# A change to a kernel

A Trainium2 kernel in raw Bass. Each change is traced through the code before it is run; then its result is given, and at the end why.

## The inputs

From the reference program:

~~~python
kernel_name = 'mk_decoder_preln_d1_seqx_r8_63ef2a'
~~~

The reference program's inputs, by name, type and shape:

~~~text
x: float32 [16, 256, 128]
ctx_1024: float32 [16, 64, 128]
mask_1x1xSxS2_ik0: int32 [1, 1, 256, 64]
L0_attn_ln_g: float32 [128]
L0_attn_ln_b: float32 [128]
L0_attn_W_in: float32 [512, 128]
L0_attn_W_x: float32 [96, 256]
L0_attn_W_dt: float32 [256, 64]
L0_attn_b_dt: float32 [256]
L0_attn_W_out: float32 [128, 256]
L0_attn_conv_w: float32 [256, 1, 4]
L0_attn_conv_b: float32 [256]
L0_attn_A_log: float32 [256, 16]
L0_attn_D_param: float32 [256]
L0_attn_alpha: float32 [1]
L0_xattn_w_q: float32 [128, 128]
L0_xattn_b_q: float32 [128]
L0_xattn_w_k: float32 [128, 128]
L0_xattn_b_k: float32 [128]
L0_xattn_w_v: float32 [128, 128]
L0_xattn_b_v: float32 [128]
L0_xattn_w_o: float32 [128, 128]
L0_xattn_b_o: float32 [128]
L0_ffn_W1: float32 [8, 128, 512]
L0_ffn_b1: float32 [8, 512]
L0_ffn_W2: float32 [8, 512, 128]
L0_ffn_b2: float32 [8, 128]
L0_ffn_Wg: float32 [128, 8]
L0_ffn_bg: float32 [8]
~~~

## The kernel

This version passes the check below. Parts that the changes do not touch are left out, as marked.

~~~python
import concourse.bass as bass
from concourse import mybir
from contextlib import ExitStack
ALU = mybir.AluOpType
ACT = mybir.ActivationFunctionType
BF16 = mybir.dt.bfloat16
F32 = mybir.dt.float32
I32 = mybir.dt.int32
U32 = mybir.dt.uint32
AX = mybir.AxisListType
P = 128
BATCH, SEQ, D = 16, 256, 128
DI, NST, DTR, TAPS = 256, 16, 64, 4
# ... lines 14 to 19 left out
DT = DI // P
# ... lines 21 to 65 left out
def decoder(nc, x, ctx_in, mask, ln_g, ln_b, W_in, W_x, W_dt, b_dt, W_out, conv_w, conv_b, A_log, D_param,
            alpha, w_q, b_q, w_k, b_k, w_v, b_v, w_o, b_o, W1, b1, W2, b2, Wg, bg,
            c_ident, c_center, c_mean, c_pick, c_pickmax, c_blk, c_iota, out):
    with ExitStack() as es:
# ... lines 70 to 75 left out
        ident = sb("ident", [P, P])
# ... lines 77 to 119 left out
        bo = sb("bo", [P, 1])
# ... lines 121 to 174 left out
        onesb = sb("onesb", [P, P], BF16)
        tri = sb("tri", [P, P], BF16)
# ... lines 177 to 236 left out
        T = [ps("T0", [P, 512]), ps("T1", [P, 512])]
# ... lines 238 to 252 left out
        s_tr = sem("s_tr")
        s_tc = sem("s_tc")
        s_pre = sem("s_pre")
# ... lines 256 to 301 left out
        s_k = sem("s_k")
        s_kp = sem("s_kp")
        s_kv = sem("s_kv")
# ... lines 305 to 350 left out
        loads = [
# ... lines 352 to 357 left out
            (bo[:, :], b_o.rearrange("(p o) -> p o", o=1)), (bv[:, :], b_v.rearrange("(p o) -> p o", o=1)),
# ... lines 359 to 370 left out
        NTURN = len(turns)
        SCALED = DT * TAPS // 4 + 2 + DT
        MIXER = DT * TAPS // 4 + 2 + DT
        NPRE = 1 + DT * TAPS + 8
# ... lines 375 to 400 left out
        def _(sp):
# ... lines 402 to 440 left out
            sp.dma_start(ident[:, :], c_ident).then_inc(s_id, 16)
# ... lines 442 to 459 left out
            for r in range(ROUNDS):
# ... lines 461 to 468 left out
                if r == 0:
                    sp.wait_ge(s_tc, NTURN - 2)
# ... lines 471 to 562 left out
        def _(pe):
            def mm(o, l, r_, start=True, stop=True, **kw):
                return pe.matmul(o, l, r_, start=start, stop=stop, **kw)
            def turn_x(r):
# ... lines 567 to 569 left out
                for t in range(NTT):
                    m = pe.transpose(M[1][:, t * P:(t + 1) * P], xin[:, t, :], ident[:, :])
# ... lines 572 to 580 left out
            def conv(r, d):
                pe.wait_ge(Aa.sem, Aa.at("h0", r))
                if r == 0:
                    pe.wait_ge(Hv.sem, Hv.at("dt", 0))
                if d == 1 and r >= 3:
                    pe.wait_ge(Fv.sem, Fv.at("lg", r - 3))
                for k in range(TAPS):
                    m = mm(M[d][:, late_half(r)], winT[:, d * TAPS + k, :], hpad[:, 0 if r else 1:, k:k + SEQ], start=k == 0, stop=k == TAPS - 1)
                m.then_inc(Ap.sem, 1)
# ... lines 590 to 596 left out
            def first_steps():
                pe.wait_ge(s_tc, MIXER - 2)
# ... lines 599 to 606 left out
            def gate_in(r):
                for d in range(DT):
                    pe.wait_ge(Aa.sem, Aa.at(f"xh{d}", r))
                    mm(M[d], winT[:, DT * TAPS + d, :], hpad[:, :, TAPS - 1:TAPS - 1 + SEQ]).then_inc(Ap.sem, 1)
            def x_proj(r):
                pe.wait_ge(Aa.sem, Aa.at("sr0", r))
                for d in range(DT):
                    m = mm(M[0][0:DTR + 1 + 2 * NST, late_half(r)], wxT[:, d, :], xh[:, r % 2, d, late_half(r)], start=d == 0, stop=d == DT - 1)
                m.then_inc(Ap.sem, 1)
            def direct(r, b):
                for d in range(DT):
                    mm(Y[:, d, :], diagD[:, d, :], xh[:, r % 2, d, b * SEQ:(b + 1) * SEQ], start=False, stop=False, skip_group_check=True)
            def steps_in(r):
                pe.wait_ge(Aa.sem, Aa.at("xd", r))
                for d in range(DT):
                    m = mm(M[d][:, late_half(r)], wdtT[:, d, :], dtr[:, late_half(r)])
                m.then_inc(Ap.sem, 1)
            def sum_states(r, k):
                b, c, d = step_of(k)
                if c == 0 and d == 0 and (b or r):
                    pe.wait_ge(s_gy, r * NB + b)
                pe.wait_ge(s_fd, r * STEPS + k + 1)
                for i in range(NC // 2):
                    m = mm(Y[:, d, :], ident[:, :], prod[:, k % RING, i, :], start=c == 0 and d == 0 and i == 0,
                           stop=c == NST // NC - 1 and i == NC // 2 - 1, skip_group_check=True)
                m.then_inc(s_ns, 1)
            def mixer_out(r):
                pe.wait_ge(s_xres, r + 1)
                mm(T[0][:, :], ident[:, :], xres[:, r % 2, :], stop=False)
                pe.wait_ge(s_gy, NB * (r + 1))
                for d in range(DT):
                    m = mm(T[0][:, :], woutT[:, d, :], gy[:, d, :], start=False, stop=d == DT - 1)
                m.then_inc(s_wo, 1)
# ... lines 640 to 646 stand in the diff
                    m = pe.transpose(T[n][:, t * P:(t + 1) * P], cin[:, 4 * n + t, :], ident[:, :])
                m.then_inc(s_ct, 1)
            def keys_values(r):
                pe.wait_ge(s_c2, r + 1)
                if r:
                    pe.wait_ge(Ta.sem, Ta.at("x2", r - 1))
                mm(T[1][:, 0:P], attT[:, 1, :], cT[:, r, :])
                for b in range(NB):
                    m = mm(T[1][:, (b + 1) * P:(b + 2) * P], cT2[:, b, :, :], attT[:, 2, :])
                m.then_inc(Tp.sem, 1)
            def att_center(r):
                pe.wait_ge(s_x1, r + 1)
                mm(T[0][:, :], center[:, :], x1T[:, r % 2, :]).then_inc(Tp.sem, 1)
            def att_variance(r):
                pe.wait_ge(Ta.sem, Ta.at("sq", r))
                pe.wait_ge(Ta.sem, Ta.at("V", r))
                mm(T[1][:, :], mean[:, :], sqt[:, :]).then_inc(Tp.sem, 1)
            def queries(r):
                pe.wait_ge(Tv.sem, Tv.at("xq", r))
                mm(T[1][:, :], attT[:, 0, :], xq[:, :]).then_inc(Tp.sem, 1)
            def scores(r, i):
                b, t = divmod(i, QT)
                if i == 0:
                    pe.wait_ge(s_kb, r + 1)
                for w in range(2):
                    for h in range(2):
                        if w == 0 and i:
                            pe.wait_ge(Tv.sem, Tv.at(f"mx{i - 1}{'ab'[h]}", r))
                        elif w == 0 and h == 0:
                            pe.wait_ge(Ta.sem, Ta.at("q", r))
                        rows = slice(64 * h, 64 * h + 64)
                        mm(T[h][:, w * SEQ:(w + 1) * SEQ], qT[rows, 1 - w, b, t * P:(t + 1) * P], Kbd[rows, 1 - w, b, :, :],
                           start=w == 0, stop=False, skip_group_check=True)
                for h in range(2):
                    mm(T[h][:, :], identb[:, :], mbias[:, t, :].unsqueeze(1).to_broadcast([P, 8, KEYS]), start=False, skip_group_check=True).then_inc(Tp.sem, 1)
            def turn_max(r):
                pe.wait_ge(Tv.sem, Tv.at("mx3b", r))
                for i in range(NB * QT):
                    m = pe.transpose(T[0][:, i * P:(i + 1) * P], mx[:, i, :], ident[:, :])
# ... lines 686 to 709 left out
            def att_out(r):
                pe.wait_ge(Tv.sem, Tv.at("n", r))
                for t in range(NTT):
                    to, tok = T[1][:, t * P:(t + 1) * P], slice(t * P, (t + 1) * P)
                    mm(to, oT[:, tok], attT[:, 3, :], stop=False)
                    m = mm(to, x1T[:, r % 2, tok], ident[:, :], start=False)
                m.then_inc(Tp.sem, 1)
            def scores_e(r):
                pe.wait_ge(Tv.sem, Tv.at("n", r))
                if r == 0:
                    pe.wait_ge(s_k, 3)
# ... lines 721 to 729 left out
            def places(r):
# ... lines 731 to 735 left out
                for c in range(2):
                    flat = hot[:, c, :, :].rearrange("p t e -> p (t e)")
                    for n in range(NTT + 1):
                        m = mm(Counts[part_of(r)], onesb[:, :] if n else tri[:, :],
                               flat[:, (NTT - n) * EXPERTS:(2 * NTT + 1 - n) * EXPERTS], start=n == 0 and c == 0, stop=n == NTT and c == 1)
                m.then_inc(Fp.sem, 1)
            def routing_constants(k):
                if k == 2:
                    pe.wait_ge(s_kv, 1)
                    mm(T[1][:, 0:EXPERTS + 1], att_nat[:, 3, :], cwg[:, :])
                    mm(T[1][:, P:P + 1], center[:, :], bo[:, :]).then_inc(s_kp, 1)
            def slot(r, k):
                ln, nxt = ahead(r)
# ... lines 749 to 762 left out
                if nxt and k == (1 if r else 6):
                    conv(r + 1, 0)
# ... lines 765 to 776 left out
                if nxt:
                    if k == (5 if r else 6):
                        conv(r + 1, 1)
# ... lines 780 to 786 left out
                if prev and not nxt and k == 5:
# ... lines 788 to 827 left out
                        keys_values(r - 1)
                        att_center(r - 1)
                    if k == 7:
                        att_variance(r - 1)
                    if k == 8:
                        queries(r - 1)
                    if 10 <= k < 14:
                        scores(r - 1, k - 10)
                    if k == 14:
                        turn_max(r - 1)
                if tail and k == 11:
                    places(r - 2)
                if prev and k >= 14:
                    scores_t(r - 1, 0, k - 14)
            pe.wait_ge(s_id, 16)
            turn_x(0)
            pe.wait_ge(s_first, FIRST)
            center_x(0)
            variance_x(0)
            pe.wait_ge(s_pre, 1 + DT * TAPS)
            def turn_weights(first, last):
                for i in range(first, last):
                    src, _, rows, cols = turns[i]
                    if 2 <= i < 4:
                        pe.wait_ge(s_tw, i - 1)
                    elif i >= 4:
                        pe.wait_ge(s_tc, i - 3)
                    for n in range(src.shape[1]):
                        m = pe.transpose(T[i % 2][0:cols, n * rows:(n + 1) * rows], src[:, n, :], ident[0:rows, 0:rows])
                    m.then_inc(s_tr, 1)
            turn_weights(0, 2)
            pe.wait_ge(s_mix, 16 * len(mixer_loads))
            turn_weights(2, MIXER)
# ... lines 861 to 867 stand in the diff
            def turn_mask():
                pe.wait_ge(s_k, 3)
                pe.wait_ge(s_cT, 2)
                for t in range(QT):
# ... lines 872 to 880 stand in the diff
                if k == 2:
                    steps_in(0)
                if k == 3:
                    turn_x(1)
                    center_x(1)
                if k == 4:
                    variance_x(1)
            def sums(r, k):
                if k >= LAG and r < ROUNDS:
                    sum_states(r, k - LAG)
                elif k < LAG and 1 <= r <= ROUNDS:
                    sum_states(r - 1, k - LAG + STEPS)
            def body(r, k):
                if r < ROUNDS - 1 or k < STEPS - RING + 1:
                    sums(r, k)
                slot(r, k)
            rounds(body)
            sum_states(ROUNDS - 1, STEPS - RING - 1)
            lasts(drain, 0, BEFORE)
            free = {}
            for r in range(SPLIT, ROUNDS):
                free[group_of(r + 2, 4) + 3] = Fv.at("lg", r)
                free[group_of(r + 2, 11) + 3] = Fv.at("pos", r)
            def tile_in(j):
                pe.wait_ge(s_nm, j + 1)
                if j == 0:
                    pe.wait_ge(Fv.sem, Fv.at("pos", SPLIT - 1))
                if j == 2:
                    pe.wait_ge(s_gy, NB * ROUNDS)
                if j > 2:
                    pe.wait_ge(s_xg, j)
                if j in free:
                    pe.wait_ge(Fv.sem, free[j])
                for i in range(GT):
                    m = pe.transpose(Turned[min(j, 2)][:, i * P:(i + 1) * P], xl[:, j % 2, i, :], ident[:, :])
# ... lines 916 to 966 left out
        def _(act):
# ... lines 968 to 993 left out
            def mixer_out(r):
# ... lines 995 to 997 left out
                A(x1T[:, r % 2, :], T[0][:, :], ACT.Identity, bias=bo[:, 0:1]).then_inc(s_x1, 1)
# ... lines 999 to 1012 left out
            def silus(r, between=False):
                for d in range(DT):
                    act.wait_ge(Ap.sem, Ap.at(f"cv{d}", r))
                    A(xh[:, r % 2, d, late_half(r)], M[d][:, late_half(r)], ACT.Silu, bias=convb[:, d:d + 1]).then_inc(Aa.sem, 1)
                for d in range(DT):
                    if between:
                        key_half(r - 2, d)
                    act.wait_ge(Ap.sem, Ap.at(f"rs{d}", r))
                    A(sres[:, r % 2, d, :], M[d], ACT.Silu).then_inc(Aa.sem, 1)
                act.preload_act_table_set(EXP_LN)
            def copy_xd(r):
                act.wait_ge(Ap.sem, Ap.at("wx", r))
                if r:
                    act.wait_ge(s_bcs, 16 * (r + 1))
                A(xdb[:, late_half(r)], M[0][0:DTR + 1 + 2 * NST, late_half(r)], ACT.Identity, bias=oner[:, 0:1]).then_inc(Aa.sem, 1)
            def log_part(r):
                act.wait_ge(Ap.sem, Ap.at("dt", r))
                if r:
                    act.wait_ge(Av.sem, Av.at("dt", r - 1))
                part = soft[:, :, late_half(r)]
                A(part, Mb[:, :, late_half(r)], ACT.Abs).then_inc(Aa.sem, 1)
                act.wait_ge(Aa.sem, Aa.at("az", r))
                A(part, part, ACT.Exp, scale=-1.0).then_inc(Aa.sem, 1)
                act.wait_ge(Aa.sem, Aa.at("ea", r))
                A(part, part, ACT.Ln, bias=onec[:, 0:1]).then_inc(Aa.sem, 1)
# ... lines 1038 to 1099 left out
            def key_half(r, w):
                if w == 0:
# ... lines 1102 to 1104 left out
                    else:
                        act.wait_ge(s_pre, NPRE + 12)
# ... lines 1107 to 1117 left out
                        rows = slice(64 * h + 32 * (1 - w), 64 * h + 32 * (2 - w))
                        m = A(qT[rows, w, :, :].rearrange("p b s -> p (b s)"), T[0][rows, :], ACT.Copy)
                m.then_inc(Ta.sem, 1)
            def exps(r, b, g):
                act.wait_ge(Tp.sem, Tp.at(f"st{b}{g}", r))
                for h in range(2):
                    hp = TRIO[g][h][0]
                    m = A(E[:, b, hp:hp + 3:2, :], T[h][:, :].rearrange("p (i s) -> p i s", i=2), ACT.Exp)
                m.then_inc(Ta.sem, 1)
            def weight_sums(r):
                act.wait_ge(Tp.sem, Tp.at("o", r))
                A(rden[:, :], T[1][:, :], ACT.Ln).then_inc(Ta.sem, 1)
                act.wait_ge(Ta.sem, Ta.at("ld", r))
                A(rden[:, :], rden[:, :], ACT.Exp, scale=-1.0).then_inc(Ta.sem, 1)
            def spreads(r):
                act.wait_ge(Ta.sem, Ta.at("x2", r))
                act.wait_ge(Fv.sem, Fv.at("nm", r))
                for t in range(NTT):
                    if t or r:
                        act.wait_ge(s_sq, r * NTT + t)
                    A(sqs[:, :], x2o[:, t, 0:D], ACT.Square, bias=x2o[:, t, NM:NM + 1], accum_out=x2o[:, t, RS:RS + 1]).then_inc(s_sq, 1)
                act.wait_ge(s_sq, (r + 1) * NTT)
                A(x2o[:, :, RS], x2o[:, :, RS], ACT.Ln, bias=epsc[:, 0:1], scale=1.0 / D).then_inc(Fa.sem, 1)
                act.wait_ge(Fa.sem, Fa.at("ln", r))
                A(x2o[:, :, RS], x2o[:, :, RS], ACT.Exp, scale=-0.5).then_inc(Fa.sem, 1)
            def expert_exps(r):
                act.wait_ge(Fv.sem, Fv.at("mn", r))
                act.wait_ge(Fg.sem, Fg.at("nl", r))
                if r:
                    act.wait_ge(Fv.sem, Fv.at(f"i{NTT - 1}", r - 1))
                for t in range(NTT):
                    at = r * NTT + t
                    m = A(pr[:, t, :], nl[:, t, :], ACT.Exp, bias=lmin[:, t:t + 1], scale=-1.0, accum_out=lsum[:, at:at + 1])
# ... lines 1151 to 1160 stand in the diff
                    square_x(1)
                if k == 4:
                    inverse_roots_x(1)
            def slot(r, k):
                ln, nxt = ahead(r)
                prev, tail = behind(r)
                if r == 0:
                    first_round(k)
                    if k in (4, 5):
                        copy_contexts(k - 4)
                    if k == 9:
                        copy_mask()
# ... lines 1173 to 1179 stand in the diff
                if prev and k == 3:
                    twice_contexts(r - 1)
                if tail and k == 4:
                    att_out(r - 2)
                if prev:
                    if k == 4:
                        mixer_out(r - 1)
                    if k == 5:
                        if tail:
                            spreads(r - 2)
                        copy_kv(r - 1)
                        att_square(r - 1)
                if k == 6:
                    copy_xh(r, 1)
                if prev and k == 6:
                    if not nxt:
                        key_blocks(r - 1)
                    att_inverse_root(r - 1)
                if k == 6:
                    decays(r, 10)
                if tail and k == 6:
                    expert_exps(r - 2)
                if nxt and k == (6 if r else 7):
                    silus(r + 1, bool(r))
                if nxt and k == (7 if r else 8):
                    copy_xd(r + 1)
                if prev and k == 8:
                    queries(r - 1)
                if nxt and k == (8 if r else 9):
                    log_part(r + 1)
                if ln and k == 13:
                    copy_x(r + 2)
# ... lines 1212 to 1216 left out
                if nxt and k == 14:
# ... lines 1218 to 1244 left out
                    if k == 9:
                        queries(r - 1)
                    if k == 7:
                        key_blocks(r - 1)
                    if k == 14:
                        copy_max(r - 1)
                    if k >= 14:
                        exps(r - 1, 0, k - 14)
            act.wait_ge(s_pre, 1)
            act.wait_ge(s_first, FIRST)
            copy_x(0)
            square_x(0)
            inverse_roots_x(0)
            act.wait_ge(s_mix, 16 * len(mixer_loads))
            def copy_weights(first, last):
                for i in range(first, last):
                    src, dst, rows, cols = turns[i]
                    act.wait_ge(s_tr, i + 1)
                    v = T[i % 2][0:cols, 0:src.shape[1] * rows].rearrange("p (n c) -> p n c", c=rows)
                    if i == SCALED:
                        A(dst, v, ACT.Copy, scale=alph[:, 0:1]).then_inc(s_tc, 1)
                    elif isinstance(dst, int):
                        A(wxT[:, dst, 0:DTR], v[:, 0, 0:DTR], ACT.Copy)
                        A(wxT[:, dst, DTR + 1:], v[:, 0, DTR:], ACT.Copy).then_inc(s_tc, 1)
                    else:
                        A(dst, v, ACT.Copy).then_inc(s_tc, 1)
            copy_weights(2, 4)
            scan_input(0)
            copy_weights(4, MIXER)
            A(Aneg[:, :, :], alog[:, :, :], ACT.Exp).then_inc(s_prea, 1)
            first_half()
            copy_xh(0, 0)
# ... lines 1277 to 1284 stand in the diff
                    decays(*divmod(g, STEPS))
                slot(r, k)
            rounds(body)
            lasts(drain, 0, BEFORE)
            def tile_in(j):
                act.wait_ge(s_tt, j + 1)
                if j >= 2:
                    act.wait_ge(s_ub, j - 1)
                A(xg[:, j % 2, :], Turned[min(j, 2)], ACT.Copy).then_inc(s_xg, 1)
            def tile_relu(j):
                act.wait_ge(s_ua, j + 1)
                if j >= 2:
                    act.wait_ge(s_dn, j - 1)
                for i in range(HC // 2):
                    A(hid[:, j % 2, i, :], Up[j % 2][0][:, i, :], ACT.Relu, bias=b1r[:, j % RINGS, i:i + 1]).then_inc(s_ra, 1)
            def scaled(i, c, h):
                a, b = PIECES[i]
                act.wait_ge(s_e[i][c], 16)
                for t in range(a, b):
                    k, at = divmod((t - a) * D, 512)
                    A(Scaled[h + k][:, at:at + D], ys[c][:, t, :], ACT.Copy, scale=wt[:, c, t:t + 1]).then_inc(s_scl, 1)
            tile_in(0)
            tile_in(1)
            for j in range(GROUPS):
                a, b = slots_of(j)
                tile_relu(j)
                if j + 2 < GROUPS:
                    tile_in(j + 2)
                lasts(drain, a, b + 1)
                if j == SOME[0] - 2:
                    act.wait_ge(s_wt, 2)
                    A(wt[:, 1, :], wt[:, 1, :], ACT.Exp).then_inc(s_wt, 1)
                if j == FINAL_AT:
# ... lines 1318 to 1335 left out
        def _(pool):
            TT = pool.tensor_tensor
            def residual(r):
# ... lines 1339 to 1341 left out
                TT(xres[:, r % 2, :], xT[:, :], xn[:, :], ALU.add).then_inc(s_xres, 1)
            def times_c(r, k):
# ... lines 1344 to 1349 left out
                TT(prod[:, k % RING, :, :], hst[:, k % RING, :, :], BC[:, (k // 2) % BCR, 1, :, :], ALU.mult).then_inc(s_pd, 1)
            def fold(r, k):
                pool.wait_ge(s_pd, r * STEPS + k + 1)
                TT(prod[:, k % RING, 0:NC // 2, :], prod[:, k % RING, 0:NC // 2, :], prod[:, k % RING, NC // 2:NC, :], ALU.add).then_inc(s_fd, 1)
            wide = [P, NTT, EXPERTS]
            def scaled_logits(r):
# ... lines 1356 to 1359 left out
                TT(lg[:, :, :], lg[:, :, :], x2o[:, :, RS:RS + 1].to_broadcast(wide), ALU.mult).then_inc(Fg.sem, 1)
                pool.wait_ge(Fg.sem, Fg.at("ml", r))
                TT(nl[:, :, :], bgn[:, :].unsqueeze(1).to_broadcast(wide), lg[:, :, :], ALU.subtract).then_inc(Fg.sem, 1)
# ... lines 1363 to 1366 left out
            def picks(r):
                pool.wait_ge(Fv.sem, Fv.at(f"i{NTT - 1}", r))
                TT(gaps[:, r * NTT:(r + 1) * NTT], top[:, :, 1], top[:, :, 0], ALU.subtract).then_inc(Fg.sem, 1)
# ... lines 1370 to 1384 left out
            def slot(r, k):
                ln, nxt = ahead(r)
# ... lines 1387 to 1392 left out
                if nxt and k == 8:
# ... lines 1394 to 1423 left out
            pool.tensor_scalar(bgn[:, :], bgs[:, :], -1.0, None, ALU.mult).then_inc(s_bg, 1)
            pool.wait_ge(s_bg, 1)
            for d in range(DT):
                pool.tensor_scalar(diagD[:, d, :], ident[:, :], dpar[:, d:d + 1], None, ALU.mult).then_inc(s_dg, 1)
# ... lines 1428 to 1452 left out
                        pool.wait_ge(s_yh, GT * (j - HALVED) + i + 1)
                    at = back[:, j % RINGS, i:i + 1]
                    pool.indirect_dma_start(out=y2d[:, :], out_offset=bass.IndirectOffsetOnAxis(ap=at, axis=0),
                                            in_=yr[:, j % YR, i, :], in_offset=None, bounds_check=2 * ROWS - 1,
                                            oob_is_err=False).then_inc(s_y[j % YR], 16)
            for j in range(GROUPS):
                a, b = slots_of(j)
                if j:
                    tile_back(j - 1)
                lasts(drain, a, b + 1)
                for n in range(2 * NTT):
                    if j == group_of(ROUNDS, STEPS - 3) + n // 2:
                        scatter(ROUNDS - 2, n)
                    if j == group_of(ROUNDS + 1, 12):
                        scatter(ROUNDS - 1, n)
            tile_back(GROUPS - 1)
        @block.vector
        def _(v):
            v.memset(Vg[:, :, :, :], 0.0)
            v.memset(ones[:, :, :], 0.0).then_inc(s_pres, 1)
            v.wait_ge(s_pres, 1)
            for i in range(2):
                for h in range(2):
                    v.memset(ones[64 * h:64 * h + 64, i, (2 * i + h) * HD:(2 * i + h + 1) * HD], 1.0)
            v.memset(wxT[:, :, DTR:DTR + 1], 0.0)
            v.memset(oner[:, :], 0.0).then_inc(s_pres, 1)
            v.wait_ge(s_pres, 2)
            v.memset(oner[DTR:DTR + 1, :], 1.0)
            v.memset(hpad[:, :, 0:TAPS - 1], 0.0)
            v.memset(dA[:, :, :, 0:1], 0.0)
            v.memset(mx[:, :, :], 0.0)
            v.memset(epsc[:, 0:1], EPS)
# ... lines 1485 to 1490 stand in the diff
            def normed(r):
                v.wait_ge(Aa.sem, Aa.at("rs", r))
                v.tensor_tensor(xn[:, :], M[0], rstd[:, :], ALU.mult).then_inc(Av.sem, 1)
            def normed_input(r):
                v.wait_ge(Aa.sem, Aa.at("rs2", r))
                v.scalar_tensor_tensor(xn2[:, :], M[0], lng[:, 0:1], sq[:, :], ALU.mult, ALU.mult).then_inc(Av.sem, 1)
            def steps(r):
                v.wait_ge(Aa.sem, Aa.at("L", r))
                part = late_half(r)
                v.scalar_tensor_tensor(dtm[:, r % 2, :, part], Mb[:, :, part], 0.0, soft[:, :, part], ALU.max, ALU.add).then_inc(Av.sem, 1)
            def first_steps():
                v.wait_ge(Ha.sem, Ha.at("L", 0))
                half = slice(0, SEQ)
                v.scalar_tensor_tensor(dtm[:, 0, :, half], Mb[:, :, half], 0.0, soft[:, :, half], ALU.max, ALU.add).then_inc(Hv.sem, 1)
            def steps_x(r, b):
                if r or b:
                    v.wait_ge(Av.sem, Av.at("dt", r))
                else:
                    v.wait_ge(Hv.sem, Hv.at("dt", 0))
                v.wait_ge(s_xc, r * NB + b + 1)
                half = slice(b * SEQ, (b + 1) * SEQ)
                v.tensor_tensor(DTX[:, :, :], dtm[:, r % 2, :, half], DTX[:, :, :], ALU.mult).then_inc(s_dx, 1)
            def inputs(r, k):
                b, c, d = step_of(k)
                if r >= 2 and k == soon(r, 10) + 1:
                    v.wait_ge(Fv.sem, Fv.at("hot", r - 2))
                if r >= 2 and k == 13:
                    v.wait_ge(Fv.sem, Fv.at("ch", r - 2))
                if r == 0 and k == 0:
                    v.wait_ge(s_b0, 16)
                elif d == 0:
                    v.wait_ge(s_bc[(k // 2) % BCR], 16 * (r * (CHUNKS // BCR) + k // 2 // BCR + 1))
# ... lines 1523 to 1526 left out
                v.tensor_tensor(U, BC[:, (k // 2) % BCR, 0, :, :], DTX[:, d, :].unsqueeze(1).to_broadcast([P, NC, SEQ]),
                                ALU.mult).then_inc(s_u, 1)
            def scan(r, k):
# ... lines 1530 to 1534 left out
                v.tensor_tensor_scan(hst[:, k % RING].rearrange("p n s -> p (n s)"), dA[:, k % RING].rearrange("p n s -> p (n s)"),
                                     U.rearrange("p n s -> p (n s)"), 0.0, ALU.mult, ALU.add).then_inc(s_sc, 1)
            def gate(r, b):
# ... lines 1538 to 1541 left out
                v.tensor_tensor(gy[:, :, half], Y[:, :, :], sres[:, r % 2, :, half], ALU.mult).then_inc(s_gy, 1)
            def att_normed(r):
                v.wait_ge(Ta.sem, Ta.at("rs", r))
                v.scalar_tensor_tensor(xq[:, :], T[0][:, :], ncbo[:, 0:1], rstdt[:, :], ALU.add, ALU.mult).then_inc(Tv.sem, 1)
# ... lines 1546 to 1550 left out
            def normalise(r):
# ... lines 1552 to 1554 left out
                v.tensor_tensor(oT[:, :], T[0][:, :], rden[:, :], ALU.mult).then_inc(Tv.sem, 1)
# ... lines 1556 to 1583 left out
                if r + 2 < ROUNDS:
                    v.wait_ge(s_sc, (r + 2) * STEPS + soon(r + 2, 10) + 1)
                v.tensor_copy(Picked[part_of(r)], topi[:, :, 0:2].rearrange("p t c -> p c t")).then_inc(Fv.sem, 1)
                v.wait_ge(Fv.sem, Fv.at("pk", r))
                every = iota[:, :].unsqueeze(1).unsqueeze(1).to_broadcast([P, 2, NTT, EXPERTS])
                v.tensor_tensor(hot[:, :, NTT:2 * NTT, :], Picked[part_of(r)].unsqueeze(3).to_broadcast([P, 2, NTT, EXPERTS]), every,
                                ALU.is_equal).then_inc(Fv.sem, 1)
            tabled = [0]
            tabled_in = [Rp[:, k, :, :].rearrange("p n s -> p (n s)") for k in range(2)]
            def then(ins):
                tabled[0] += 1
                ins.then_inc(s_t, 1)
                v.wait_ge(s_t, tabled[0])
            def places(r):
                v.wait_ge(Fp.sem, Fp.at("pf", r))
                if r + 2 < ROUNDS:
                    v.wait_ge(s_sc, (r + 2) * STEPS + 13)
                got = Counts[part_of(r)].rearrange("p (t e) -> p t e", e=EXPERTS)
                placed = Placed[part_of(r)]
                from_ = base[:, 1 - r % 2, :] if r else first[:, :]
                v.tensor_tensor(placed, got, from_.unsqueeze(1).to_broadcast([P, NTT + 1, EXPERTS]), ALU.add).then_inc(Fv.sem, 1)
                v.wait_ge(Fv.sem, Fv.at("pos", r))
                v.tensor_copy(base[:, r % 2, :], placed[:, NTT, :]).then_inc(Fv.sem, 1)
                v.tensor_tensor(chosen[:, :, :, :], hot[:, :, NTT:2 * NTT, :], placed[:, 0:NTT, :].unsqueeze(1).to_broadcast([P, 2, NTT, EXPERTS]),
                                ALU.mult).then_inc(Fv.sem, 1)
                v.wait_ge(Fv.sem, Fv.at("ch", r))
                if r == SPLIT - 1:
                    then(v.tensor_tensor(Full, placed[:, NTT, :], first[:, :], ALU.subtract))
                if r:
                    v.wait_ge(Fg.sem, Fg.at("sl", r - 1))
                v.tensor_reduce(slotf[:, :, :], chosen[:, :, :, :], AX.X, ALU.add).then_inc(Fv.sem, 1)
            def middle(r, k):
                ln, nxt = ahead(r)
# ... lines 1617 to 1625 stand in the diff
                        logits(r - 2)
                if k == 11 and r < ROUNDS:
                    gate(r, 0)
                if nxt and k == 12:
                    steps(r + 1)
                if prev and k == 13:
                    maxima(r - 1, 2)
            def slot(r, k):
                ln, nxt = ahead(r)
                prev, tail = behind(r)
                if r == 0 and k in (1, 4):
                    routing_constants(k)
                if r == 0 and k == 0:
                    attention_scale()
                if prev and k == 2:
                    gate(r - 1, 1)
                if tail and k == 3:
                    normalise(r - 2)
                if prev and k == 9:
                    att_normed(r - 1)
                if tail and k == soon(r, 10):
                    select(r - 2)
                if prev:
                    if k in (11, 12):
                        maxima(r - 1, k - 11)
                    if k == 13:
                        maxima(r - 1, 3)
                if tail and k == 12:
                    places(r - 2)
                if k == 7:
                    steps_x(r, 1)
                    if tail:
                        least(r - 2)
                if nxt and k == 15:
# ... lines 1660 to 1678 left out
                    if k == 8:
                        att_normed(r - 1)
                    if 10 <= k < 14:
                        maxima(r - 1, k - 10)
            v.wait_ge(s_first, FIRST)
            v.wait_ge(s_tap, 16 * len(tap_loads))
            for d in range(DT):
                for k in range(TAPS):
                    v.tensor_scalar(win_tap[:, d * TAPS + k, :], win_nat[:, d, :], convw[:, d, k:k + 1], None, ALU.mult).then_inc(s_pre, 1)
            for i in range(2):
                v.wait_ge(s_tr, i + 1)
                v.tensor_copy(winT[:, i * TAPS:(i + 1) * TAPS, :], T[i][:, :].rearrange("p (n c) -> p n c", c=P)).then_inc(s_tw, 1)
            normed(0)
            normed_input(0)
            v.wait_ge(s_w, WALL)
            n = 1 + DT * TAPS
            def nxt_(ins):
                nonlocal n
                n += 1
                ins.then_inc(s_pre, 1)
                v.wait_ge(s_pre, n)
            nxt_(v.tensor_copy(identb[:, :], ident[:, :]))
            for h in range(2):
                half = slice(64 * h, 64 * h + 64)
                nxt_(v.tensor_copy(twice[half, :, :], ident[half, half].unsqueeze(1).to_broadcast([64, 2, KEYS])))
            v.wait_ge(s_prea, 1)
            nxt_(v.tensor_scalar(Aneg[:, :, :], Aneg[:, :, :], -1.0, None, ALU.mult))
            nxt_(v.tensor_scalar(keep[:, :, :], mask_i[:, :, :], 0.0, None, ALU.not_equal))
            nxt_(v.tensor_scalar(mbias[:, :, :], keep[:, :, :], -MASKED, MASKED, ALU.mult, ALU.add))
            for t in range(QT):
                nxt_(v.tensor_copy(mbias2[:, t, :, :], mbias[:, t, :].unsqueeze(1).to_broadcast([P, 2, KEYS])))
            assert n == NPRE
# ... lines 1711 to 1718 stand in the diff
                nxt_(v.tensor_scalar(qscale[:, :], parity[:, :], float(HD) ** -0.5, None, ALU.mult))
                nxt_(v.tensor_scalar(qbias[:, :], qscale[:, :], bq[:, 0:1], None, ALU.mult))
                for w in range(2):
                    o = (1 - w) * GW
                    nxt_(v.tensor_scalar(kscale[:, w, :], blk4[:, :], parity[:, w:w + 1], None, ALU.mult))
                    nxt_(v.tensor_tensor(kshift[:, w, :], ident[:, o:o + HP // 2], ident[:, 64 + o:64 + o + HP // 2], ALU.add))
# ... lines 1725 to 1737 stand in the diff
                    v.wait_ge(s_k, 3)
            def body(r, k):
                inputs(r, k)
                middle(r, k)
                scan(r, k)
                slot(r, k)
            rounds(body)
            def whole_groups(to, have, over, total, started):
                test, least = (ALU.is_gt, 0) if started else (ALU.is_ge, 1)
                each = [P, EXPERTS, MOST]
                then(v.tensor_tensor(over, have.unsqueeze(2).to_broadcast(each),
                                     rows[:, least:least + MOST].unsqueeze(1).to_broadcast(each), test))
                then(v.tensor_reduce(total, over, AX.X, ALU.add))
                then(v.tensor_scalar(to, total, float(GROUP), None, ALU.mult))
            def taken(i, parts):
                q = parts * EXPERTS
                lo, hi, _ = STAGES[i]
                then(v.memset(cut[:, 0:1], float(lo * GROUP)))
                then(v.tensor_scalar(cut[:, 1:q + 1], ends[:, 0:q], float(hi * GROUP), None, ALU.min))
                then(v.tensor_tensor(count[:, 0:q], cut[:, 1:q + 1], cut[:, 0:q], ALU.subtract))
                for a in range(parts):
                    then(v.tensor_tensor(bounds[:, 0, :], bounds[:, 0, :], count[:, a * EXPERTS:(a + 1) * EXPERTS], ALU.add))
            def first_table():
                hi = STAGES[0][1]
                wide = [P, hi, EXPERTS]
                over = tabled_in[0][:, P:P + EXPERTS * MOST].rearrange("p (e g) -> p e g", e=EXPERTS)
                held, total, closes = (tabled_in[1][:, k * EXPERTS:(k + 1) * EXPERTS] for k in range(3))
                begins, found = tabled_in[0][:, 0:hi], tabled_in[0][:, 32:32 + hi]
                hops = jump[:, 0:EXPERTS]
                pa, ps_ = (tabled_in[k][:, P:P + hi * EXPERTS].rearrange("p (g e) -> p g e", e=EXPERTS) for k in range(2))
                v.wait_ge(s_sc, ROUNDS * STEPS)
                whole_groups(held, Full, over, total, False)
                then(v.tensor_scalar(hops, held, -1.0, float(ROWS), ALU.mult, ALU.add))
                then(v.tensor_tensor_scan(closes, onesb[:, 0:EXPERTS], held, 0.0, ALU.mult, ALU.add))
                then(v.tensor_tensor(pa, rows[:, 0:hi].unsqueeze(2).to_broadcast(wide), closes.unsqueeze(1).to_broadcast(wide), ALU.is_ge))
                then(v.tensor_tensor(ps_, pa, hops.unsqueeze(1).to_broadcast(wide), ALU.mult))
                then(v.tensor_reduce(begins, ps_, AX.X, ALU.add))
                then(v.tensor_tensor(table[:, 0, 0:hi], begins, rows[:, 0:hi], ALU.add))
                then(v.tensor_reduce(found, pa, AX.X, ALU.add))
# ... lines 1777 to 1782 left out
            def table_counts(i):
                then(v.tensor_tensor(full[:, :], base[:, (STAGES[i][2] - 1) % 2, :], first[:, :], ALU.subtract))
# ... lines 1785 to 1789 left out
            def table_bounds(i):
# ... lines 1791 to 1795 left out
                then(v.tensor_tensor(count[:, 0:q].rearrange("p (a e) -> p a e", e=EXPERTS), bounds[:, 1:parts + 1, :], bounds[:, 0:parts, :], ALU.subtract))
                then(v.tensor_tensor_scan(ends[:, 0:q], onesb[:, 0:q], count[:, 0:q], float(lo * GROUP), ALU.mult, ALU.add))
                then(v.tensor_tensor(offs[:, 0:q], count[:, 0:q], ends[:, 0:q], ALU.subtract))
                then(v.tensor_tensor(split, split, bounds[:, 0:parts, :], ALU.add))
                then(v.tensor_tensor(split, split, first[:, :].unsqueeze(1).to_broadcast([P, parts, EXPERTS]), ALU.add))
                then(v.tensor_scalar(offs[:, q:q + 1], ends[:, q - 1:q], -1.0, float(EXPERTS * ROWS), ALU.mult, ALU.add))
                then(v.tensor_tensor(jump[:, 0:q], offs[:, 1:q + 1], offs[:, 0:q], ALU.subtract))
            def table_rows(i):
# ... lines 1804 to 1808 left out
                then(v.tensor_tensor(ps_, pa, jump[:, 0:q].unsqueeze(1).to_broadcast(wide), ALU.mult))
                then(v.tensor_reduce(start[:, at], ps_, AX.X, ALU.add))
                then(v.scalar_tensor_tensor(start[:, at], start[:, at], offs[:, 0:1], numbers, ALU.add, ALU.add))
                then(v.tensor_copy(table[:, 0, at], start[:, at]))
            def table_experts(i):
# ... lines 1814 to 1818 left out
                then(v.tensor_reduce(expert[:, at], pa, AX.X, ALU.add))
                then(v.tensor_scalar(expert[:, at], expert[:, at], -1.0, None, ALU.add))
# ... lines 1821 to 1825 left out
            def tile_norm(j):
# ... lines 1827 to 1830 left out
                for i in range(GT):
                    m = v.tensor_scalar(xl[:, j % 2, i, :], xr[:, n, i, 0:D], xr[:, n, i, NM:NM + 1], xr[:, n, i, RS:RS + 1], ALU.add, ALU.mult)
                m.then_inc(s_nm, 1)
                v.tensor_scalar(late[:, j % 2, :], xr[:, n, :, E0], expert[:, j:j + 1], float(ROWS), ALU.not_equal, ALU.mult).then_inc(s_late, 1)
# ... lines 1835 to 1837 left out
                v.tensor_tensor(back[:, n, :], late[:, j % 2, :], xr[:, n, :, ID], ALU.add).then_inc(s_late, 1)
            def tile_relu(j):
# ... lines 1840 to 1842 left out
                for i in range(HC // 2):
                    c = HC // 2 + i
                    v.tensor_scalar(hid[:, j % 2, c, :], Up[j % 2][1][:, i, :], b1r[:, j % RINGS, c:c + 1], 0.0, ALU.add, ALU.max).then_inc(s_rb, 1)
            def tile_out(j):
# ... lines 1847 to 1850 left out
                if j >= HALVED:
                    for i in range(GT):
                        v.wait_ge(s_hf, GT * (j - HALVED) + i + 1)
                        v.tensor_tensor(yr[:, j % YR, i, :], Halves[i], b2r[:, j % RINGS, :], ALU.add).then_inc(s_yh, 1)
                    return
                v.tensor_tensor(yr[:, j % YR, :, :], Down, b2r[:, j % RINGS, :].unsqueeze(1).to_broadcast([P, GT, D]), ALU.add).then_inc(s_ys, 1)
            def softmax_gaps():
# ... lines 1858 to 1861 left out
                v.tensor_tensor(wt[:, 1, :], gaps[:, :], wt[:, 0, :], ALU.mult).then_inc(s_wt, 1)
            def weights():
                v.wait_ge(s_wt, 3)
                v.tensor_scalar(wt[:, 0, :], wt[:, 1, :], 1.0, None, ALU.add).then_inc(s_wt, 1)
# ... lines 1866 to 1868 left out
                v.tensor_tensor(wt[:, 1, :], wt[:, 1, :], wt[:, 0, :], ALU.mult).then_inc(s_wt, 1)
# ... lines 1870 to 1872 left out
            def weighted(i):
# ... lines 1874 to 1876 left out
                for t in range(a, b):
                    v.scalar_tensor_tensor(acc[:, t, :], ys[1][:, t, :], wt[:, 1, t:t + 1], acc[:, t, :], ALU.mult, ALU.add).then_inc(s_res[i], 1)
            def added(i, done, scaled, h, n=1):
# ... lines 1880 to 1883 left out
                for k in range(n):
                    part = spread_out(i)[:, k * 512:(k + 1) * 512]
                    v.tensor_tensor(part, Scaled[h + k][:, :], part, ALU.add).then_inc(s_res[i], 1)
# ... lines 1887 to 1933 left out
def constants():
# ... lines 1935 to 1940 left out
    return {"ident": eye, "center": eye - np.float32(1.0 / D), "mean": np.full((P, P), 1.0 / D, np.float32),
# ... lines 1942 to 1957 left out
~~~

## The check

Each version is built for the chip and then run in the instruction-level simulator with its race detector on. The run must end, and the outputs must be finite and agree with the reference within bounds. A version can fail by a data race, a semaphore race, a deadlock, NaN or inf, wrong values, a read of memory that it has not written, or a refusal by the build. The simulator fills memory that was never written with NaN and refuses most reads of bytes that still belong to an earlier tile.

## Change 1, to the kernel above

~~~diff
--- before.py
+++ after.py
@@ -640,7 +640,7 @@
             def turn_contexts(n):
                 if n == 0:
                     pe.wait_ge(s_c, 16)
-                    pe.wait_ge(s_pre, NPRE + 1)
+                    pe.wait_ge(s_kv, 1)
                 else:
                     pe.wait_ge(s_k, 3)
                 for t in range(4):
@@ -861,7 +861,10 @@
             first_conv()
             first_steps()
             pe.wait_ge(s_w, WALL)
-            turn_weights(MIXER, NTURN)
+            turn_weights(MIXER, NTURN - 1)
+            conv(0, 0)
+            turn_weights(NTURN - 1, NTURN)
+            conv(0, 1)
             pe.wait_ge(s_tc, NTURN - 2)
             mm(T[0][:, SEQ + 8:SEQ + 8 + EXPERTS], center[:, :], wgs[:, :])
             mm(T[0][:, SEQ:SEQ + 1], attT[:, 3, :], bv[:, :]).then_inc(s_tr, 1)
@@ -872,9 +875,6 @@
                     m = pe.transpose(Tb[:, t * P:(t + 1) * P], mbias2[:, t, :, :], identb[:, :])
                 m.then_inc(s_mk, 1)
             def first_round(k):
-                if k == 0:
-                    conv(0, 0)
-                    conv(0, 1)
                 if k == 1:
                     gate_in(0)
                     x_proj(0)
@@ -1151,10 +1151,8 @@
                 m.then_inc(Fa.sem, 1)
             def first_round(k):
                 if k == 0:
-                    silus(0)
+                    copy_xd(0)
                 if k == 1:
-                    copy_xd(0)
-                if k == 2:
                     log_part(0)
                 if k == 3:
                     copy_x(1)
@@ -1173,7 +1171,7 @@
                 if tail:
                     if k < 2:
                         exps(r - 2, 1, k)
-                if nxt and k == (1 if r else 5):
+                if nxt and k == (1 if r else 6):
                     scan_input(r + 1)
                 if tail and k == 2:
                     weight_sums(r - 2)
@@ -1277,8 +1275,10 @@
             act.wait_ge(s_pre, NPRE)
             decays(0, 0)
             decays(0, 1)
+            copy_weights(MIXER, NTURN - 1)
             decays(0, 2)
-            copy_weights(MIXER, NTURN)
+            copy_weights(NTURN - 1, NTURN)
+            silus(0)
             def body(r, k):
                 g = r * STEPS + k + (4 if 7 <= k < 13 else 3)
                 if k != 13 and g < ROUNDS * STEPS:
@@ -1485,6 +1485,7 @@
             v.memset(epsc[:, 1:2], EPS * EPS)
             v.memset(hot[:, :, :, :], 0.0)
             v.memset(onesb[:, :], 1.0)
+            v.memset(tri[:, 0:1], 0.0)
             v.memset(cwg[:, EXPERTS:EXPERTS + 1], -1.0 / D)
             v.memset(bounds[:, 0, :], 0.0)
             v.memset(onec[:, :], 1.0).then_inc(s_pre, 1)
@@ -1617,9 +1618,9 @@
                 prev, tail = behind(r)
                 if r == 0 and k == 3:
                     steps(0)
-                if r == 0 and k == 5:
+                if r == 0 and k == 6:
                     normed(1)
-                if nxt and k == (1 if r else 5):
+                if nxt and k == (1 if r else 6):
                     normed_input(r + 1)
                 if tail:
                     if k == 5:
@@ -1711,8 +1712,6 @@
             first_steps()
             steps_x(0, 0)
             def attention_scale():
-                v.wait_ge(s_tr, NTURN + 1)
-                nxt_(v.tensor_tensor(bo[:, :], bo[:, :], T[0][:, SEQ:SEQ + 1], ALU.add))
                 nxt_(v.tensor_reduce(blk4[:, :], blk[:, :].rearrange("p (a j) -> p j a", j=HP // 2), AX.X, ALU.add))
                 nxt_(v.tensor_reduce(quads[:, :], blk[:, :].rearrange("p (q j) -> p q j", j=HP // 2), AX.X, ALU.add))
                 nxt_(v.tensor_tensor(parity[:, :], quads[:, 0:2], quads[:, 2:4], ALU.add))
@@ -1725,13 +1724,14 @@
                     nxt_(v.tensor_scalar(kshift[:, w, :], kshift[:, w, :], -1.0, None, ALU.mult))
             def routing_constants(k):
                 if k == 1:
+                    v.wait_ge(s_tr, NTURN + 1)
+                    nxt_(v.tensor_tensor(bo[:, :], bo[:, :], T[0][:, SEQ:SEQ + 1], ALU.add))
                     v.tensor_copy(cwg[:, 0:EXPERTS], T[0][:, SEQ + 8:SEQ + 8 + EXPERTS]).then_inc(s_kv, 1)
                     v.tensor_scalar(first[:, :], iota[:, :], float(ROWS), None, ALU.mult).then_inc(s_kv, 1)
                     v.wait_ge(s_id0, 4)
-                    v.tensor_tensor_scan(tri[:, :], onesb[:, :], ident[:, :], 0.0, ALU.mult, ALU.add).then_inc(s_kv, 1)
-                    v.wait_ge(s_kv, 3)
-                    v.tensor_tensor(tri[:, :], tri[:, :], ident[:, :], ALU.subtract).then_inc(s_k, 1)
+                    v.tensor_tensor_scan(tri[:, 1:P], onesb[:, 1:P], ident[:, 0:P - 1], 0.0, ALU.mult, ALU.add).then_inc(s_k, 1)
                 else:
+                    v.wait_ge(s_kv, 2)
                     v.wait_ge(s_kp, 1)
                     v.tensor_copy(wowg[:, :], T[1][:, 0:EXPERTS + 1]).then_inc(s_k, 1)
                     v.tensor_scalar(ncbo[:, :], T[1][:, P:P + 1], -1.0, None, ALU.mult).then_inc(s_k, 1)
~~~

### Trace

1. Hunks in diff order.
 - PE `turn_contexts(0)`: the guard `s_pre >= NPRE + 1` becomes `s_kv >= 1` (bank T[0]).
 - PE preamble: `conv(0, 0)` goes between turns NTURN-2 and NTURN-1, and `conv(0, 1)` after the last turn (M[0], M[1], Ap).
 - PE `first_round(0)`: loses both convs.
 - ACT `first_round`: `copy_xd(0)` moves to k=0 and `log_part(0)` to k=1.
 - ACT `slot`: first-round `scan_input(1)` moves from k=5 to 6.
 - ACT preamble: `copy_weights` is split around `decays(0, 2)`, then `silus(0)`.
 - DVE: new memset of `tri[:, 0:1]`.
 - DVE `middle`: `normed(1)` and `normed_input(1)` move from k=5 to 6.
 - DVE `attention_scale`: loses the `s_tr` wait and the `bo` add.
 - DVE `routing_constants`: gains both. `tri` becomes one shifted scan that increments s_k, s_kv now totals 2, and the `s_kv >= 2` wait moves to k=4.

2. T[0] guard. T[0] columns SEQ and SEQ+8.. are read by the `bo` add and by the `cwg` copy. Can the context transposes overwrite them early? DVE at k=1 runs `nxt_(... bo ...)`, which waits for its own completion, then the `cwg` copy with `.then_inc(s_kv, 1)`. So `s_kv >= 1` comes after both reads. The increment on `first` is later in the same in-order queue, so the value 1 belongs to the copy. The new guard covers a read that NPRE+1 alone did not.

3. PE preamble, numbers. DT*TAPS//4 = 2, so MIXER = 2+2+2 = 6. Turn i waits `s_tc >= i-3`, the copy of turn i-2 (the first ACT copy is turn 2). Turn NTURN-1 waits NTURN-4, the copy of turn NTURN-3, which lies inside `copy_weights(MIXER, NTURN - 1)` or earlier. ACT reaches those copies after `decays(0, 0)` and `decays(0, 1)`, which come before the splits just as they did.

4. Can `conv(0, 0)` hang PE? It waits for Aa "h0" (`scan_input(0)`, ahead of `copy_weights(4, MIXER)` on ACT) and for Hv "dt". DVE `first_steps` needs Ha "L" from ACT `first_half()`, fed by PE `first_steps()`, which is issued before the convs. DVE's earlier waits are `s_w`, `s_prea` (before `first_half` on ACT) and its own s_pre. None needs a later PE instruction.

5. Do the convs overwrite live PSUM? The removed position also stood behind `s_tc >= NTURN - 2`, which implied that ACT had finished its preamble. The late halves of M[0] and M[1] share banks with the first-half results that DVE `first_steps` reads through Mb. Hv "dt" increments when that read completes, and that read itself waited on Ha "L", the last first-half ACT step by name. `copy_xh(0, 0)` comes later on ACT; its body is left out. `steps_x` multiplies DTX after waiting s_xc, which suggests that it fills DTX from xh rather than reading M. `silus(0)` writes xh's late half, while the first half is the other columns.

6. ACT `silus(0)` before the rounds: can it cycle with PE? It first needs cv0 and cv1, both now in PE's preamble. It then needs rs0 and rs1 from `gate_in(0)` at PE k=1. Between them PE waits `s_tc >= NTURN - 2`, supplied by `copy_weights(NTURN - 1, NTURN)` just before `silus(0)`. `sums(0, 0)` and `sums(0, 1)` issue nothing if LAG exceeds 1; LAG's value and part of PE `slot` are left out. `gate_in` waits for xh0 and xh1, which silus supplies before it blocks. M[0] is overwritten only after the xh0 read.

7. Meanwhile DVE needs decays 0, 1 and 2 for its first three scans; all are issued before `silus(0)`. At k=1 it waits `s_tr >= NTURN + 1`: NTURN turn increments plus the `bv` matmul, issued after `conv(0, 1)` and with no dependence on `silus`. DVE at k=3 runs `steps(0)` and needs "L". ACT gives it at k=1 after decays 3 and 4, earlier than the old k=2 after decays 5. PE `steps_in(0)` at k=2 needs "xd", which ACT produces at k=0 from `x_proj(0)` at PE k=1. If `routing_constants(2)` precedes it on PE, its `s_kv >= 1` comes from DVE k=1, not from ACT's later work. No loop remains here.

8. Semaphore order by name. Ap stays cv0, cv1, rs0, rs1, wx, dt. Aa stays xh, sr, xd, then the log chain, then round 1's copy_x. Av keeps steps(0) before normed(1) before normed_input(1). Named counts, on the printed order, stay valid.

9. The shift to k=6. DVE `middle(0, 6)` runs normed(1) after Aa "rs" from ACT k=4, then normed_input(1). ACT k=6 runs scan_input(1). PE `conv(1, 0)` at k=6 waits "h0", and `silus(1)` is at ACT k=7. M[0], which holds the centred x, is overwritten only after "h0", hence after both DVE reads. PE pauses at k=6 having issued its sum for 6-LAG, and DVE needs only scans through 5 to reach the middle of 6. This ends without a cycle.

10. s_pre totals. `attention_scale` printed: blk4, quads, parity, qscale, qbias (5), kscale and kshift twice (4), negation twice (2) = 11; `bo` makes 12 at k=1. `key_half` waits NPRE+12, still reached. `nxt_` numbers by trace order, and slot(0,0) precedes slot(0,1).

11. `bo` readers: PE `routing_constants(2)` sits behind `s_kv >= 1`. ACT `mixer_out(0)` in round 1 reads the T[0] that PE filled after that wait, so the update reaches it too.

12. `tri` values. Old: scan [j>=p] minus ident = [j>p]. New, for j>=1: the sum of ident[p, 0..j-1] = [j>p]; column 0 is memset to 0, also right. Outputs 1:P from onesb 1:P and ident 0:P-1 are 127 elements each. The bf16 start at byte 2 is element-aligned, as the Trainium skill's SBUF page requires. Both inputs start at partition 0. The column-0 memset precedes `onec`'s increment on DVE, and many s_pre waits follow.

13. s_k still totals 3: scan, wowg, ncbo. The `s_kv >= 2` at k=4 is met by cwg and first. The only other printed waiter on s_kv asks for 1; a left-out waiter for 3 cannot be ruled out, and the verdict does not rest on it.

14. Weighing: no printed line breaks. The riskiest new access is `conv(0, 0)` into M's late halves during the preamble, closed by `pe.wait_ge(Hv.sem, Hv.at("dt", 0))`. The early `silus(0)` is closed by its copies standing before it. The forecast is a pass.

Verdict before the run: it passes the check (chance of passing: 80 in 100).

### Result

The version passed the check. It also gave the right result on a Trainium2 chip.

## Why change 1 passed

A near version failed with a data race:

~~~text
PsumBankConflict: PSUM bank conflict (core 0): Activation READ(T0) and the earlier DVE READ(T0) both use PSUM bank 6, partitions 0-31, and nothing orders them: the earlier instruction is DVE instruction #59 and engine Activation is only synchronized with DVE instructions through #57.
Prior Instruction I-7782 : DVE TensorCopy wait:S[s_pre]>=29 out=[dt.float32@cwg_set:[[9, 128], [1, 8]]] in=[dt.float32@T0_set+264:[[512, 128], [1, 8]]]  update:S[s_kv]++1
Current Instruction I-4534 : ACT Activation wait:S[s_tr]>=9 out=[dt.float32@b1T_set:[[32, 128], [1, 32]]] in=[dt.float32@T0_set:[[512, 128], [1, 32]], 0, 1, 0] func=ActivationFunctionType.Copy  update:S[s_tc]++1
~~~

From that version to this one:

~~~diff
--- before.py
+++ after.py
@@ -642,5 +642,4 @@
                     pe.wait_ge(s_c, 16)
                     pe.wait_ge(s_kv, 1)
-                    pe.wait_ge(s_tc, NTURN - 2)
                 else:
                     pe.wait_ge(s_k, 3)
@@ -865,7 +864,7 @@
             turn_weights(MIXER, NTURN - 1)
             conv(0, 0)
+            turn_weights(NTURN - 1, NTURN)
             conv(0, 1)
-            turn_weights(NTURN - 1, NTURN)
-            pe.wait_ge(s_tc, NTURN - 3)
+            pe.wait_ge(s_tc, NTURN - 2)
             mm(T[0][:, SEQ + 8:SEQ + 8 + EXPERTS], center[:, :], wgs[:, :])
             mm(T[0][:, SEQ:SEQ + 1], attT[:, 3, :], bv[:, :]).then_inc(s_tr, 1)
@@ -1156,6 +1155,4 @@
                 if k == 1:
                     log_part(0)
-                if k == 2:
-                    copy_weights(NTURN - 1, NTURN)
                 if k == 3:
                     copy_x(1)
@@ -1279,6 +1276,7 @@
             decays(0, 0)
             decays(0, 1)
+            copy_weights(MIXER, NTURN - 1)
             decays(0, 2)
-            copy_weights(MIXER, NTURN - 1)
+            copy_weights(NTURN - 1, NTURN)
             silus(0)
             def body(r, k):
~~~

It could most easily break in T[0]. The last weight turn, the `wgs`/`bv` matmuls and the DVE `cwg` copy all use that bank.

The message's `S[s_tr]>=9` on the `b1T` copy fits `act.wait_ge(s_tr, i + 1)` with i = 8, so NTURN = 9, and 8 % 2 selects T[0]. ACT copies turns 2 to 8, seven s_tc increments, which is NTURN - 2. `pe.wait_ge(s_tc, NTURN - 2)` therefore holds the matmuls until that last read is complete. Their s_tr increment is the tenth, and DVE waits `s_tr >= NTURN + 1` before the `bo` add and the `cwg` copy.

The near version waited only for NTURN - 3 = 6, turns 2 to 7, and left `copy_weights(NTURN - 1, NTURN)` to ACT's k = 2. That copy needed only s_tr 9, so nothing ordered it against the `cwg` read: columns 0 to 31 against 264 to 271, in one bank.

The rule stands in the message and in the Trainium skill's PSUM page: two engines on one bank and quadrant must be ordered, read against read and disjoint columns included. This version's chip run was right; the near version on a chip is not run.

The trace in hindsight. The forecast was right. The deciding wait, `s_tc >= NTURN - 2`, appears in steps 5 and 6, but only as the old guard of the convs into M and as a possible hang; no step asked whether ACT's last T[0] read precedes DVE's, and step 14 put the main risk in M. Step 2 treated T[0] only against the context transposes.

Step 13 is false: "The only other printed waiter on s_kv asks for 1". Two others are printed, in `turn_contexts` and PE `routing_constants`; both ask for 1. Step 1 is loose in saying that "the `s_kv >= 2` wait moves to k=4": the old wait at k=1 was for 3, and the one at k=4 is a new wait for 2. Step 4's list of DVE's earlier waits is incomplete: it leaves out `s_pres`, `s_first`, `s_tap`, `s_tr` and the two on Aa, none of which needs a PE instruction after the convs. Step 10's 12 is borne out: NPRE = 17 and the message shows `s_pre>=29`.

Steps 5, 6 and 9 rest partly on left-out bodies (`copy_xh`, LAG and PE `slot`, `scan_input`); the pass settles those doubts, and step 13's of a waiter for 3, for this version.

To carry over. When copies out of a shared PSUM bank are split or moved past later work, recount the semaphore value that covers the last copy, and check that every other engine's next access to that bank, reads of other columns included, waits behind it.
